# A change to a kernel

A Trainium2 kernel in raw Bass. Each change is traced through the code before it is run; then its result is given, and at the end why.

## The inputs

From the reference program:

~~~python
kernel_name = 'mk_flamingo_gated_d2_seqx_r8_30edf2'
~~~

The reference program's inputs, by name, type and shape:

~~~text
x: float32 [8, 256, 256]
ctx_1024: float32 [8, 64, 128]
g_xattn: float32 [2]
g_ffn: float32 [2]
L0_xattn_Wq: float32 [256, 2048]
L0_xattn_Wk: float32 [128, 2048]
L0_xattn_Wv: float32 [128, 2048]
L0_xattn_Wo: float32 [2048, 256]
L0_xattn_gq: float32 [128]
L0_xattn_gk: float32 [128]
L0_ffn_router_weight: float32 [64, 256]
L0_ffn_e_bias: float32 [64]
L0_ffn_w_gate: float32 [64, 256, 88]
L0_ffn_w_up: float32 [64, 256, 88]
L0_ffn_w_down: float32 [64, 88, 256]
L0_ffn_sh_gate: float32 [256, 88]
L0_ffn_sh_up: float32 [256, 88]
L0_ffn_sh_down: float32 [88, 256]
L1_xattn_Wq: float32 [256, 256]
L1_xattn_bq: float32 [256]
L1_xattn_Wk: float32 [128, 256]
L1_xattn_bk: float32 [256]
L1_xattn_Wv: float32 [128, 256]
L1_xattn_bv: float32 [256]
L1_xattn_Wkv_dca: float32 [128, 512]
L1_xattn_bkv_dca: float32 [512]
L1_xattn_qn_w: float32 [16]
L1_xattn_qn_b: float32 [16]
L1_xattn_kn_w: float32 [16]
L1_xattn_kn_b: float32 [16]
L1_xattn_kn_dca_w: float32 [16]
L1_xattn_kn_dca_b: float32 [16]
L1_xattn_Wo: float32 [256, 256]
L1_xattn_bo: float32 [256]
L1_ffn_gate_weight: float32 [8, 256]
L1_ffn_gate_up_weights: float32 [8, 352, 256]
L1_ffn_down_weights: float32 [8, 256, 176]
L1_ffn_shared_gate_up: float32 [704, 256]
L1_ffn_shared_down: float32 [256, 352]
~~~

## The kernel

This version passes the check below. Parts that the changes do not touch are left out, as marked.

~~~python
from contextlib import ExitStack
import concourse.bass as bass
from concourse import mybir
F32 = mybir.dt.float32
F32R = mybir.dt.float32r
I32 = mybir.dt.int32
ACT = mybir.ActivationFunctionType
ALU = mybir.AluOpType
AX = mybir.AxisListType
P = 128
B, SQ, DIM = 8, 256, 256
SKV, CDIM = 64, 128
# ... lines 13 to 15 left out
NG = NT // G
C = DIM // P
# ... lines 18 to 22 left out
H1, D1, MAIN = 16, 16, 48
QK = G * H1 + H1
E1, F1 = 8, 176
W1 = (E1 + 2) * F1
FC = -(-W1 // P)
# ... lines 28 to 30 left out
class Ring:
    def __init__(self, banks, full, free):
        self.banks, self.full, self.free = banks, full, free
    def end(self):
        return RingEnd(self)
class RingEnd:
    def __init__(self, ring):
        self.ring, self.base, self.even, self.k = ring, 0, 0, 0
    def at(self, before, each=0, i=0):
        assert each % 2 == 0
        self.base, self.even, self.k = before + each * i, before % 2, 0
# ... lines 42 to 50 left out
    def read(self, eng):
        pos, bank = self._take()
        eng.wait_ge(self.ring.full, pos + 1)
        return bank
    def evacuated(self, eng, back=1):
        eng.wait_ge(self.ring.free, self.base + self.k - back + 1)
    def skip(self, n):
        self.k += n
class Chain:
    def __init__(self, eng, sem):
        self.eng, self.sem, self.base, self.k = eng, sem, 0, 0
    def at(self, base):
        self.base, self.k = base, 0
    def add(self, ins):
        ins.then_inc(self.sem, 1)
        self.k += 1
        return self.k
    def wait(self, k=None):
        self.eng.wait_ge(self.sem, self.base + (self.k if k is None else k))
def flamingo(nc, a, out, stages=4):
    with ExitStack() as ctx:
        def sb(name, shape, dt=F32, scope=ctx):
            return scope.enter_context(nc.sbuf_tensor(name, shape, dt))
        def sem(name):
            return ctx.enter_context(nc.semaphore(name))
        bank = [ctx.enter_context(nc.psum_tensor(f"bank{n}", [P, 512], F32)) for n in range(8)]
        q_ring = Ring([bank[0], bank[1]], sem("q_full"), sem("q_free"))
        s_ring = Ring([bank[2], bank[3]], sem("s_full"), sem("s_free"))
        t_ring = Ring([bank[4], bank[5]], sem("t_full"), sem("t_free"))
        o_banks = [bank[6], bank[7]]
# ... lines 81 to 90 left out
        same = ExitStack()
        xnT = sb("xnT", [P, C, G * P], scope=same)
        same.close()
# ... lines 94 to 99 left out
        attnT = sb("attnT", [P, 2, 8, P])
# ... lines 101 to 105 left out
        before = sb("before", [P, 8, 8])
# ... lines 107 to 120 left out
        first = ExitStack()
        loaded = ExitStack()
        wq = sb("wq", [P, C, H0 * D0], scope=loaded)
        loaded.close()
        wq_lo = sb("wq_lo", [P, C, H0 * D0], F32R, scope=first)
        wq_hi = sb("wq_hi", [P, C, H0 * D0], F32R, scope=first)
        wk = sb("wk", [P, H0 * D0], scope=first)
        wvT = sb("wvT", [D0, H0, CDIM], scope=first)
        wo = sb("wo", [P, H0, DIM], scope=first)
        wvo = wo
        ctxK = sb("ctxK", [P, P], scope=first)
        ctxV = sb("ctxV", [P, 2, 3 * SKV], scope=first)
        raw = sb("raw", [P, 2, G, H0 * SKV], scope=first)
        qT = sb("qT", [P, 3, G * P], scope=first)
        xnT_top = sb("xnT_top", [P, C, G * P], F32R, scope=first)
        q2_hi = sb("q2_hi", [P, 3, G * P], F32R, scope=first)
        q2_lo = sb("q2_lo", [P, 3, G * P], F32R, scope=first)
# ... lines 138 to 140 left out
        ksq = attnT[:].rearrange("p b h t -> p (b h) t")
        kstat = sb("kstat", [P, 2, H0], scope=first)
        kT = sb("kT", [P, H0, P], scope=first)
        vw = sb("vw", [P, 2, 8, DIM], scope=first)
        qvar = sb("qvar", [P, G * H0], scope=first)
        rq = sb("rq", [P, G * H0], scope=first)
        first.close()
        rows = ExitStack()
        xw = sb("xw", [P, 2, G, ROW], scope=rows)
        acc_rows = sb("acc_rows", [P, 2, NA, G, DIM], scope=rows)
        keyT = sb("keyT", [P, T // 2], scope=rows)
        rows.close()
        gu_hi = sb("gu_hi", [P, 2 * G * ROW + 2 * NA * G * DIM + T // 2 + 2 * DIM], F32R)[:, 0:C * 5 * 4 * F1].rearrange(
            "p (c e g n) -> p c e g n", c=C, e=5, g=2)
        second = ExitStack()
        sh_g = sb("sh_g", [I0, G * P], scope=second)
        sh_h = sb("sh_h", [I0, G * P], scope=second)
        w_gu = sb("w_gu", [P, 4, 2, C, 2 * I0], scope=second)
        w_dn = sb("w_dn", [I0, 4, 2, DIM], scope=second)
        xg = sb("xg", [P, 4, 2, ROW], scope=second)
        xgT = sb("xgT", [P, 2, 2, C, P], scope=second)
        act_g = sb("act_g", [I0, 2, 2 * P], scope=second)
        act_h = sb("act_h", [I0, 2, 2 * P], scope=second)
        y = sb("y", [P, 4, 2, DIM], scope=second)
        src_now = sb("src_now", [P, 4, 2], I32, scope=second)
        dst_now = sb("dst_now", [P, 4, 2], I32, scope=second)
        second.close()
        loaded = ExitStack()
# ... lines 169 to 175 stand in the diff
        act_v = soft[:].rearrange("p j n -> p (j n)")[:, 0:2 * FC * P].rearrange("p (b n) -> p b n", b=2)
        logits = sb("logits", [P, G * E1])
        rank_t = sb("rank_t", [P, 2, G * E1 * E1])
        gate_s = sb("gate_s", [P, 3, G * E1])
        head_mask = sb("head_mask", [P, 8])
        qk1 = sb("qk1", [P, QK, D1])
        heads = ExitStack()
        qk1_sq = sb("qk1_sq", [P, QK, D1], scope=heads)
        q1T = sb("q1T", [P, C, G * P], scope=heads)
        heads.close()
        xnT_split = sb("xnT_split", [P, QK * D1 + C * G * P], F32R)
        xnT_hi, xnT_lo = (xnT_split[:, n * C * G * P:(n + 1) * C * G * P].rearrange("p (c t) -> p c t", c=C)
# ... lines 188 to 196 stand in the diff
        wkv1 = sb("wkv1", [P, 2, 2 * DIM])
        wo1 = sb("wo1", [P, C, DIM])
        bq1 = sb("bq1", [P, DIM])
        bkv1 = sb("bkv1", [P, 2 * DIM])
        bo1 = sb("bo1", [1, DIM])
        norm_cols = sb("norm_cols", [P, 6])
        w_mean = sb("w_mean", [P, 6, H1])
        table = nc.dram_tensor("table", (T + 1, ROW), F32, kind="Internal").ap()
        acc = [nc.dram_tensor(f"acc{n}", (T + CAP, DIM), F32, kind="Internal").ap() for n in range(NA)]
        const_ready = sem("const_ready")
        ident_zero = sem("ident_zero")
        x_loaded = sem("x_loaded")
        x_rest_loaded = sem("x_rest_loaded")
# ... lines 210 to 256 left out
        w3_loaded = sem("w3_loaded")
        w4_loaded = sem("w4_loaded")
        mask_step = sem("mask_step")
        k1_ready = sem("k1_ready")
        k_blocks_ready = sem("k_blocks_ready")
        w3_centred = sem("w3_centred")
        q1_squared = sem("q1_squared")
        q1_ready = sem("q1_ready")
        c1_full = sem("c1_full")
        c1_ready = sem("c1_ready")
        w_rounded = sem("w_rounded")
        w_split = sem("w_split")
        xn_rounded = sem("xn_rounded")
# ... lines 270 to 275 stand in the diff
        Q_PREP, Q_STEP = 4, 20
        S_PREP, S_STEP = 8, 16
        T_PREP, T_STEP = 8, 16
        T_HEADS = 8
        Q2, S2, T2 = Q_STEP * NG, S_PREP + S_STEP * NG, T_STEP * NG
        QR, SR, TR, TRF = 2, 2, 4, 3
        Q3, S3, T3 = Q2 + QR * NG, S2 + SR * NG, T2 + TR * NG + 1
        NQ = E0 // 8
        Q4, S4, T4 = Q3 + 4 * NQ, S3 + 4 * NQ, T3 + 4 * NQ
        QA, SA, TA = 4, 8, 18
        W3 = 7 + 2 * 2
        TF = 6
        Q5, S5, T5 = Q4 + QA * NG, S4 + SA * NG, T4 + TA * NG
        QM, SM, TM, TMF = 20, 20, 20, 4
        block = ctx.enter_context(nc.Block())
        @block.sync
        def _(sp):
# ... lines 293 to 311 left out
            with sp.Fori(0, NG) as i:
# ... lines 313 to 330 left out
            for b0 in (0, SKV):
                sp.dma_start(bkv1[b0:b0 + MAIN, :], a["L1_bkv_main"].partition_broadcast(MAIN)).then_inc(w3_loaded, 16)
                sp.dma_start(bkv1[b0 + MAIN:b0 + SKV, :], a["L1_xattn_bkv_dca"].partition_broadcast(
                    SKV - MAIN)).then_inc(w3_loaded, 16)
# ... lines 335 to 337 left out
            with sp.Fori(1, NQ) as i:
# ... lines 339 to 349 left out
            def next_context(i):
                sp.wait_ge(t_ring.full, T4 + 1 if i is first_group else T4 + TF + TA * (i - 1) + 1)
                sp.dma_start(ctx_rows[:], ctx_d[(i + 1) * P:(i + 2) * P, :] if i is first_group else
# ... lines 353 to 359 left out
            full = (FC - 1) * P
            sp.dma_start(dn1[:, 0:FC - 1, :], a["L1_down"][0:full, :].rearrange("(f p) n -> p f n", p=P)).then_inc(
                w4_loaded, 16)
            sp.dma_start(dn1[0:W1 - full, FC - 1, :], a["L1_down"][full:W1, :]).then_inc(w4_loaded, 16)
            sp.dma_start(gate1[:], a["L1_gateT"].rearrange("(c p) e -> p c e", p=P)).then_inc(w4_loaded, 16)
            with sp.Fori(1, NG - 1) as i:
# ... lines 366 to 370 left out
        def _(pool):
# ... lines 372 to 374 left out
            pool.memset(before[:], 1.0).then_inc(ident_zero, 1)
# ... lines 376 to 380 left out
            pool.affine_select(out=before[:], in_=before[:], compare_op=ALU.is_gt, fill=0.0,
# ... lines 382 to 384 left out
            def split_squares(i):
                for h in range(H0):
                    pool.wait_ge(q2_ready, H0 * i + h + 1)
                    pool.tensor_tensor(q2_lo[:, h % 3, :], q2[h % 2], q2_hi[:, h % 3, :],
                                       ALU.subtract).then_inc(q2_split, 1)
            with pool.Fori(0, NG) as i:
# ... lines 391 to 397 left out
            def scatter(i, q):
                pool.wait_ge(y_ready, 4 * i + q + 1)
                for e in range(2):
                    if not (i is first_step and q == 0):
# ... lines 402 to 418 left out
            with pool.Fori(1, NQ - 1) as i:
# ... lines 420 to 422 left out
            def key_blocks(i):
                pool.wait_ge(t_ring.free, T4 + TA * i + (TF - 2 if i is first_group else 0))
                for b in range(2):
                    for c in range(C):
                        pool.tensor_tensor(
                            k_blocks[:, b, c], k1T[:, c, b * SKV:(b + 1) * SKV].unsqueeze(1).to_broadcast([P, 8, SKV]),
                            head_mask[:].unsqueeze(2).to_broadcast([P, 8, SKV]), ALU.mult).then_inc(k_blocks_ready, 1)
# ... lines 430 to 433 left out
            pool.affine_select(out=head_mask[:], in_=head_mask[:], compare_op=ALU.is_ge, fill=0.0, base=0,
                               pattern=[[-D1, 8]], channel_multiplier=1).then_inc(mask_step, 1)
            pool.wait_ge(mask_step, 2)
            pool.affine_select(out=head_mask[:], in_=head_mask[:], compare_op=ALU.is_ge, fill=0.0, base=D1 - 1,
                               pattern=[[D1, 8]], channel_multiplier=-1).then_inc(mask_step, 1)
# ... lines 439 to 441 left out
            with pool.Fori(1, NG - 1) as i:
# ... lines 443 to 445 left out
        def _(dve):
            qr = q_ring.end()
# ... lines 448 to 471 left out
            def over_head(v, n=D1):
# ... lines 473 to 486 left out
            def row_apply(i):
                for j in range(G):
                    dve.tensor_scalar(xn[:, j, :], x[:, G * i + j, :], mv[:, j, 0:1], rstd[:, j:j + 1],
                                      ALU.subtract, ALU.mult).then_inc(xn_ready, 1)
# ... lines 491 to 495 left out
            def keys_in():
                for g in range(4):
                    dve.tensor_copy(ksb[:, 4 * g:4 * g + 4, :], qr.read(dve)[:].rearrange(
                        "p (h d) -> p h d", h=4)).then_inc(q_ring.free, 1)
            def key_norm(back):
                qr.evacuated(dve, back)
# ... lines 502 to 509 left out
            def over(v):
                return v.unsqueeze(2).to_broadcast([P, H0, SKV])
            def residual(m, j, i=None, gate=0, one_bank=False):
                dve.wait_ge(o_full, G * m + j + 1)
                i = m if i is None else i
                xj = x[:, G * i + j, :]
                dve.scalar_tensor_tensor(out=xj, in0=o_banks[0 if one_bank else j % 2][:, 0:DIM],
# ... lines 517 to 521 left out
            def softmax_pieces(i, par):
# ... lines 523 to 531 left out
                def shift(j):
                    dve.tensor_tensor(tile(j), tile(j), over(small[:, j, 0, 0:H0]), ALU.subtract).then_inc(shifted, 1)
# ... lines 534 to 540 left out
                def divide(j, before):
                    if before is not None:
                        dve.wait_ge(t_ring.full, before)
# ... lines 544 to 554 left out
            def split_tokens(i):
                dve.wait_ge(xnT_rounded, i + 1)
                dve.tensor_tensor(xnT_rest[:], xnT[:], xnT_top[:], ALU.subtract).then_inc(xnT_ready, 1)
            split_tokens(0)
            for g in range(4):
                dve.wait_ge(wq_rounded, g + 1)
                w = slice(512 * g, 512 * (g + 1))
                dve.tensor_tensor(wq_lo[:, :, w], wq[:, :, w], wq_hi[:, :, w], ALU.subtract).then_inc(wq_split, 1)
            def step(i, first_, last):
# ... lines 564 to 575 left out
                for h in range(H0):
                    dve.tensor_copy(qT[:, h % 3, :], qr.read(dve)[:]).then_inc(q_ring.free, 1)
                    if not first_:
                        run = pieces.get(h, ())
                        for piece, j in zip(run[0::2], run[1::2]):
                            if piece is divide:
# ... lines 582 to 606 left out
            with dve.Fori(1, NG - 1) as i:
# ... lines 608 to 610 left out
            def shared_product(i):
                qr.at(Q2, QR, i)
                for half in range(2):
                    dve.wait_ge(s_ring.free, S2 + SR * i + half + 1)
                    h = slice(half * 2 * P, (half + 1) * 2 * P)
                    dve.tensor_tensor(sh_h[:, h], sh_g[:, h], qr.read(dve)[0:I0, 0:2 * P],
# ... lines 617 to 645 left out
            def rank_below(dst, v, count, t0, t1):
# ... lines 647 to 652 left out
                ch.add(dve.tensor_tensor(r1, r1, before[:].unsqueeze(1).to_broadcast([P, G, 8, 8]), ALU.mult))
# ... lines 654 to 667 left out
            def route(i, last):
# ... lines 669 to 688 left out
                ch.add(dve.tensor_scalar(dup, cnt, 1.5, 1.0, ALU.is_ge, ALU.subtract))
# ... lines 690 to 738 left out
            with dve.Fori(0, NG - 1) as i:
# ... lines 740 to 770 left out
            def experts(i, last):
                qr.at(Q3, 4, i)
                for q in range(4):
# ... lines 774 to 776 left out
                    b = qr.read(dve)
                    dve.tensor_tensor(act_h[:, q % 2, :], act_g[:, q % 2, :], b[0:I0, 0:2 * P],
                                      ALU.mult).then_inc(q_ring.free, 1)
                    if i is not first_step:
# ... lines 781 to 784 left out
                    for e in range(2):
                        dve.tensor_scalar(y[:, q, e, :], o_banks[q % 2][:, e * DIM:(e + 1) * DIM],
# ... lines 787 to 790 left out
            with dve.Fori(1, NQ - 1) as i:
                experts(i, False)
            def centre_weights():
# ... lines 794 to 797 left out
                for n, v in enumerate(heads_of):
                    sl.add(dve.tensor_reduce(w_mean[:, n, :], v, AX.X, ALU.add))
                sl.wait()
                for n, v in enumerate(heads_of):
                    dve.scalar_tensor_tensor(out=v, in0=over_head(w_mean[:, n, :]), scalar=-1.0 / D1, in1=v,
# ... lines 803 to 805 left out
            def project_keys(par):
                b = qr.read(dve)[:].rearrange("p (s h d) -> p s h d", s=2, h=H1)
                bias = bkv1[:].rearrange("p (s h d) -> p s h d", s=2, h=H1)
                def values(o, bt, v_):
                    rows = slice(o * SKV, (o + 1) * SKV)
                    return dve.tensor_tensor(
                        v_blocks[rows, par, bt, :, o, :], v_[rows].rearrange("p (q o) d -> p q o d", o=2)[:, :, o, :],
# ... lines 813 to 816 left out
                b = qr.read(dve)[:, 0:DIM].rearrange("p (h d) -> p h d", h=H1)
                values(0, 1, b)
                values(1, 0, b).then_inc(q_ring.free, 1)
            def project_queries():
                for half in range(2):
                    dve.tensor_tensor(
                        qk1[:, 2 * half * H1:2 * (half + 1) * H1, :].rearrange("p (j h) d -> p j (h d)", j=2),
                        qr.read(dve)[:].rearrange("p (j n) -> p j n", j=2),
                        bq1[:].unsqueeze(1).to_broadcast([P, 2, DIM]), ALU.add).then_inc(q_ring.free, 1)
            def deviation(i):
# ... lines 827 to 829 left out
                ch.add(dve.tensor_scalar(qk1_stat[:, 0, :], qk1_stat[:, 0, :], 1.0 / D1, EPS1, ALU.mult, ALU.add))
# ... lines 831 to 840 left out
            SPANS = ((0, MAIN), (MAIN, SKV))
            def soft_spans(j):
                s_ = soft[:, j, :].rearrange("p (h k) -> p h k", h=H1)
                return [(s_[:, :, lo:hi], hi - lo, slice(n * H1, (n + 1) * H1)) for n, (lo, hi) in enumerate(SPANS)]
            def soft2_front(i, j):
# ... lines 846 to 849 left out
                for v, n, at in soft_spans(j):
                    dve.tensor_tensor(v, v, over_head(small[:, j, 0, at], n), ALU.subtract).then_inc(shifted, 1)
# ... lines 852 to 856 left out
                ch.add(dve.reciprocal(small[:, j, 1, :], small[:, j, 1, :]))
                ch.wait()
                for v, n, at in soft_spans(j):
                    dve.tensor_tensor(v, v, over_head(small[:, j, 1, at], n), ALU.mult).then_inc(attn_ready, 1)
            def context_out(i, j):
                dve.wait_ge(c1_full, G * i + j + 1)
                dve.tensor_copy(c1[:, j % 2, :], o_banks[j % 2][:, 0:DIM]).then_inc(c1_ready, 1)
            def attention_out(i, j):
                dve.wait_ge(o_full, G * (2 * NG + i) + j + 1)
                xj = x[:, G * i + j, :]
                dve.scalar_tensor_tensor(out=xj, in0=o_banks[j % 2][:, DIM:2 * DIM], scalar=gates[:, 1:2], in1=xj,
                                         op0=ALU.mult, op1=ALU.add).then_inc(o_read, 1)
# ... lines 869 to 874 stand in the diff
            def attention(i, norm, last):
                ch.at(ATT_BASE + FRONT_CHAIN + NORMED_CHAIN + ATT_CHAIN * i)
                qr.at(Q4 + QA, QA, i)
                soft2_front(i, 0)
                soft2_front(i, 1)
                soft2_back(i, 0)
                if not last:
                    project_keys((i + 1) % 2)
                soft2_front(i, 2)
                if not last:
                    project_queries()
                soft2_back(i, 1)
# ... lines 887 to 925 left out
            ch.add(dve.memset(v_blocks[:], 0.0))
# ... lines 927 to 946 left out
            normed(1, EPS0)
            for i in range(2, NG):
                add_up(i)
            dve.wait_ge(acc_used, NA * NG)
            assert ch.k == 1 + FRONT_CHAIN + NORMED_CHAIN
            with dve.Fori(0, NG - 2) as i:
                attention(i, i + 2, False)
            attention(NG - 2, 0, False)
            attention(NG - 1, None, True)
            GATE_CHAIN = 5 + 6
            def gating(i):
                t0, t1 = rank_t[:, 0, :], rank_t[:, 1, :]
# ... lines 959 to 965 stand in the diff
                dve.wait_ge(gate_exp, i + 1)
                ch.add(dve.tensor_reduce(sm, by8(lg), AX.X, ALU.add))
                ch.wait()
                ch.add(dve.reciprocal(sm, sm))
                ch.wait()
                ch.add(dve.tensor_tensor(by8(lg), by8(lg), wide_(sm), ALU.mult))
                ch.wait()
# ... lines 973 to 980 stand in the diff
                        at = (2 * p + e) * F1
                        ins = dve.scalar_tensor_tensor(
                            out=act_v[:, j % 2, at:at + F1], in0=sg[:, (j + p) % 2, e * F1:(e + 1) * F1],
# ... lines 984 to 1008 stand in the diff
            MIX_CHAIN = GATE_CHAIN + NORMED_CHAIN
            ch.at(MIX_BASE - GATE_CHAIN - 1)
            ch.add(dve.memset(combine_w[:, :, E1:E1 + 2], 1.0))
# ... lines 1012 to 1018 stand in the diff
        @block.scalar
        def _(act):
            sr, tr, qr = s_ring.end(), t_ring.end(), q_ring.end()
            act.dma_start(gates[:, 0:2], a["g_xattn"].partition_broadcast(P)).then_inc(gates_loaded, 16)
            act.dma_start(gates[:, 2:4], a["g_ffn"].partition_broadcast(P)).then_inc(gates_loaded, 16)
            act.dma_start(gqk[:, 0:1], a["L0_xattn_gq"].unsqueeze(1)).then_inc(gqk_loaded, 16)
            act.dma_start(gqk[:, 1:2], a["L0_xattn_gk"].unsqueeze(1)).then_inc(gqk_loaded, 16)
            act.dma_start(rwT[:], a["L0_ffn_router_weightT"].rearrange("(c p) e -> p c e", p=P)).then_inc(r_loaded, 16)
            act.dma_start(e_bias[:], a["L0_ffn_e_bias"].partition_broadcast(P)).then_inc(r_loaded, 16)
            act.dma_start(sh_gu[:], a["L0_ffn_sh_gu"].rearrange("(c p) e -> p c e", p=P)).then_inc(r_loaded, 16)
            act.dma_start(sh_dn[:], a["L0_ffn_sh_down"]).then_inc(r_loaded, 16)
            def context_in(par):
                act.activation(ctxK[:], tr.read(act)[:, 0:P], ACT.Copy).then_inc(t_ring.free, 1)
                b = tr.read(act)
                act.activation(ctxV[:, par, 0:P], b[:, 0:P], ACT.Copy)
                act.activation(ctxV[:, par, P:P + SKV], b[:, 0:SKV], ACT.Copy).then_inc(t_ring.free, 1)
            def keys_in():
                for g in range(4):
                    act.activation(kT[:, 4 * g:4 * g + 4, :], tr.read(act)[:].rearrange(
                        "p (h k) -> p h k", h=4), ACT.Copy, scale=gscale[:]).then_inc(t_ring.free, 1)
            def values_in():
                for p in range(8):
                    b = sr.read(act)
                    lo = vw[0:SKV, :, p, :]
                    act.activation(lo, b[0:SKV, :].rearrange("p (b n) -> p b n", b=2), ACT.Copy)
                    act.activation(vw[SKV:P, 0, p, :], b[SKV:P, DIM:2 * DIM], ACT.Copy)
                    act.activation(vw[SKV:P, 1, p, :], b[SKV:P, 0:DIM], ACT.Copy).then_inc(s_ring.free, 1)
# ... lines 1046 to 1049 left out
            def attn_out(j):
                for g in range(2):
                    act.activation(attnT[:, j % 2, 4 * g:4 * g + 4, :], tr.read(act)[:].rearrange(
                        "p (h t) -> p h t", h=4), ACT.Copy).then_inc(t_ring.free, 1)
            def tokens_in():
                for c in range(C):
                    b = tr.read(act)
                    act.activation(xnT_top[:, c, :], b[:], ACT.Copy)
                    act.activation(xnT[:, c, :], b[:], ACT.Copy).then_inc(t_ring.free, 1)
                act.drain().then_inc(xnT_rounded, 1)
            def fold_in(half):
                for p in range(4 * half, 4 * half + 4):
                    act.activation(wvo[:, 2 * p:2 * p + 2, :], sr.read(act)[:].rearrange("p (o n) -> p o n", o=2),
                                   ACT.Copy).then_inc(s_ring.free, 1)
# ... lines 1064 to 1069 left out
            for g in range(4):
                w = slice(512 * g, 512 * (g + 1))
                act.activation(wq_hi[:, :, w], wq[:, :, w], ACT.Copy).then_inc(wq_rounded, 1)
# ... lines 1073 to 1075 left out
            def step(i, first_, last):
# ... lines 1077 to 1081 left out
                def scores_out(pair):
                    b = sr.read(act)
                    act.activation(raw[:, i % 2, :, 2 * pair * SKV:2 * (pair + 1) * SKV],
                                   b[:].rearrange("p (j n) -> p j n", j=G), ACT.Copy).then_inc(s_ring.free, 1)
                exps, outs = {2: 0, 3: 1, 8: 2, 12: 3}, {5: 0, 8: 1, 12: 2, 15: 3}
                for h in range(H0):
                    qr.skip(1)
                    qr.evacuated(act)
# ... lines 1090 to 1105 left out
            with act.Fori(1, NG - 1) as i:
                step(i, False, False)
            step(NG - 1, False, True)
            def route_front(i):
                sr.at(S2, SR, i)
                for c in range(C):
                    act.activation(xnT[:, c, :], tr.read(act)[:], ACT.Copy).then_inc(t_ring.free, 1)
                act.wait_ge(table_stored, 16 * i if i is not first_group else 16)
                act.activation(xw[:, i % 2, :, 0:DIM], xn[:], ACT.Copy)
                act.activation(sigs[:, i % 2, :], tr.read(act)[:, 0:G * E0], ACT.Sigmoid).then_inc(t_ring.free, 1)
                if i is not first_group:
                    act.wait_ge(q_ring.free, Q2 + QR * i)
                for half in range(2):
                    act.activation(sh_g[:, half * 2 * P:(half + 1) * 2 * P], sr.read(act)[0:I0, 0:2 * P],
# ... lines 1120 to 1131 left out
            def route(i, half, last):
# ... lines 1133 to 1136 left out
                act.activation(keyT[rows, bass.ds(G * P * (i - half * (NG // 2)), G * P)], tr.read(act)[rows, :],
                               ACT.Copy).then_inc(t_ring.free, 1)
            with act.Fori(0, NG // 2) as i:
                route(i, 0, False)
            with act.Fori(NG // 2, NG - 1) as i:
# ... lines 1142 to 1144 left out
            act.activation(slotsT[:], tr.read(act)[:, 0:E0], ACT.Copy).then_inc(t_ring.free, 1)
            def transposed(q):
                act.activation(xgT[:, q % 2], tr.read(act)[:].rearrange(
                    "p (e c t) -> p e c t", e=2, c=C), ACT.Copy).then_inc(t_ring.free, 1)
            def experts(i, last):
                tr.at(T3 + 1, 4, i)
                sr.at(S3, 4, i)
                for q in range(4):
                    act.activation(act_g[:, q % 2, :], sr.read(act)[0:I0, 0:2 * P],
# ... lines 1154 to 1158 left out
            with act.Fori(0, NQ - 1) as i:
                experts(i, False)
            experts(NQ - 1, True)
            def front(i):
                b = tr.read(act)
                for kind, (lo, hi) in enumerate(((0, MAIN), (MAIN, SKV))):
                    dst = ctx1T[:, kind, :].rearrange("p (b k) -> p b k", b=3)
                    src = b[:, 0:P].rearrange("p (b k) -> p b k", b=2)
                    act.activation(dst[:, 0:2, lo:hi], src[:, :, lo:hi], ACT.Copy)
                    ins = act.activation(dst[:, 2, lo:hi], src[:, 0, lo:hi], ACT.Copy)
                ins.then_inc(t_ring.free, 1)
                for c in range(C):
                    act.activation(xnT[:, c, :], tr.read(act)[:], ACT.Copy).then_inc(t_ring.free, 1)
# ... lines 1172 to 1174 left out
            def keys1_in():
                src = tr.read(act)[:, 0:C * P].rearrange("p (n k) -> p n k", k=SKV)
                dst = k1T[:].rearrange("p c (b k) -> p (c b) k", b=2)
                for n, (lo, hi) in enumerate(((0, MAIN), (MAIN, SKV))):
                    ins = act.activation(dst[:, :, lo:hi], src[:, :, lo:hi], ACT.Identity,
                                         scale=norm_cols[:, 2 + 2 * n:3 + 2 * n], bias=norm_cols[:, 3 + 2 * n:4 + 2 * n])
                ins.then_inc(t_ring.free, 1)
            def queries1_in():
                for c in range(C):
                    act.activation(q1T[:, c, :], tr.read(act)[:], ACT.Identity, scale=norm_cols[:, 0:1],
                                   bias=norm_cols[:, 1:2]).then_inc(t_ring.free, 1)
            def scores_in(i):
                for j in range(G):
                    for c in range(C):
                        act.activation(soft[:, j, c * 512:(c + 1) * 512], sr.read(act)[:], ACT.Copy,
                                       scale=float(D1) ** -0.5).then_inc(s_ring.free, 1)
            def mixture_front():
                for c in range(C):
                    b = tr.read(act)
                    act.activation(xnT_hi[:, c, :], b[:], ACT.Copy)
                    act.activation(xnT[:, c, :], b[:], ACT.Copy).then_inc(t_ring.free, 1)
                act.drain().then_inc(xn_rounded, 1)
                for half in range(2):
                    act.activation(logits[:, half * 2 * E1:(half + 1) * 2 * E1], tr.read(act)[:, 0:2 * E1],
                                   ACT.Copy).then_inc(t_ring.free, 1)
# ... lines 1200 to 1202 left out
            def attention(i, last):
# ... lines 1204 to 1210 left out
                def attn_out(j):
                    for g in range(2):
                        act.activation(attnT[:, j % 2, 4 * g:4 * g + 4, :], tr.read(act)[:].rearrange(
                            "p (h t) -> p h t", h=4), ACT.Copy).then_inc(t_ring.free, 1)
                def context_out(j):
                    act.activation(c1T[:, j % 2], tr.read(act)[:, 0:DIM].rearrange("p (c t) -> p c t", c=C),
                                   ACT.Copy).then_inc(t_ring.free, 1)
                def round_weights(p):
                    act.activation(gu_hi[:, :, p], gu1[:, :, p], ACT.Copy).then_inc(w_rounded, 1)
# ... lines 1220 to 1250 left out
                    scores_in(i + 1)
            act.wait_ge(w3_loaded, 16 * W3)
            act.wait_ge(mask_step, 4)
            sr.at(S4)
            tr.at(T4)
            front(0)
            squares(0)
            keys1_in()
            queries1_in()
            scores_in(0)
            with act.Fori(0, NG - 1) as i:
                attention(i, False)
            attention(NG - 1, True)
# ... lines 1264 to 1294 stand in the diff
        def _(pe):
            qr, sr, tr = q_ring.end(), s_ring.end(), t_ring.end()
            def context_in(m):
                pe.wait_ge(ctx_loaded, 16 * (m + 1))
                for _ in range(2):
                    pe.transpose(tr.fill(pe)[:, 0:P], ctx_rows[:], ident[:]).then_inc(t_ring.full, 1)
            def keys():
                for g in range(4):
                    pe.matmul(qr.fill(pe)[:], ctxK[:], wk[:, 512 * g:512 * (g + 1)],
                              start=True, stop=True).then_inc(q_ring.full, 1)
            def transpose_keys(m):
                pe.wait_ge(kn_ready, m + 1)
                for g in range(4):
# ... lines 1308 to 1321 left out
            def values(par):
                for p in range(8):
                    b = sr.fill(pe)
                    for o in range(2):
                        mm = pe.matmul(b[:, o * DIM:(o + 1) * DIM], ctxV[:, par, o * SKV:o * SKV + P],
                                       wvo[:, 2 * p + o, :], start=True, stop=True)
                    mm.then_inc(s_ring.full, 1)
            def transpose_xn(m):
# ... lines 1330 to 1335 left out
                tr.evacuated(pe)
            pe.wait_ge(const_ready, 2)
            context_in(0)
            tr.evacuated(pe)
# ... lines 1340 to 1353 left out
            def output(i, j):
                tr.evacuated(pe)
                pe.wait_ge(o_read, G * i + j + 2)
                for p in range(8):
                    mm = pe.matmul(o_banks[0][:, 0:DIM], attnT[:, j % 2, p, :], vw[:, j // 2, p, :],
                                   start=(p == 0), stop=(p == 7))
                mm.then_inc(o_full, 1)
            def step(i, first_, last):
# ... lines 1362 to 1368 left out
                def scores(h, done):
                    qr.evacuated(pe, done - h)
                    pe.wait_ge(q2_split, H0 * i + h + 1)
                    place = [(h ^ 1) if j >= 2 else h for j in range(G)]
                    for half in range(2):
                        at, row = slice(half * 2 * P, (half + 1) * 2 * P), place[2 * half]
                        for n, v in enumerate((q2_hi, q2_lo)):
# ... lines 1376 to 1382 left out
                    for j in range(G):
                        at = (2 * j + place[j] % 2) * SKV
                        mm = pe.matmul(s_bank[0][:, at:at + SKV], qT[:, h % 3, j * P:(j + 1) * P],
                                       kT[:, h, (j // 2) * SKV:(j // 2 + 1) * SKV], start=True, stop=True)
# ... lines 1387 to 1389 left out
                for h in range(H0):
# ... lines 1391 to 1395 left out
                    for n, (w, v, c) in enumerate(terms):
# ... lines 1397 to 1425 left out
            def route_front(i):
# ... lines 1427 to 1435 left out
                for half in range(2):
                    for ring, end, o in ((s_ring, sr, 0), (q_ring, qr, I0)):
                        b = end.fill(pe)
# ... lines 1439 to 1450 left out
            def route(i, last):
# ... lines 1452 to 1455 left out
                for j in range(G):
                    pe.wait_ge(o_read, G * (NG + i) + j + 1)
                    pe.matmul(o_banks[j % 2][:, 0:DIM], sh_h[:, j * P:(j + 1) * P], sh_dn[:], start=True,
# ... lines 1459 to 1465 left out
            with pe.Fori(0, NG - 1) as i:
# ... lines 1467 to 1479 left out
            def experts(i, last):
# ... lines 1481 to 1483 left out
                for q in range(4):
                    pe.wait_ge(w_loaded[q], 32 * (i + 1))
                    tr.evacuated(pe)
                    for ring, end, o in ((s_ring, sr, 0), (q_ring, qr, I0)):
                        b = end.fill(pe)
# ... lines 1489 to 1495 left out
                    qr.evacuated(pe)
                    if q < 2:
                        pe.wait_ge(y_ready if i is not first_step else o_read,
                                   4 * i + q - 1 if i is not first_step else 2 + 2 * NT)
                    else:
                        pe.wait_ge(y_ready, 4 * i + q - 1)
                    for e in range(2):
                        mm = pe.matmul(o_banks[q % 2][:, e * DIM:(e + 1) * DIM], act_h[:, q % 2, e * P:(e + 1) * P],
# ... lines 1504 to 1509 left out
            with pe.Fori(1, NQ - 1) as i:
# ... lines 1511 to 1513 left out
            def front(i):
                pe.wait_ge(ctx_loaded, 16 * (NG + i + 1))
                pe.transpose(tr.fill(pe)[:, 0:P], ctx_rows[:], ident[:]).then_inc(t_ring.full, 1)
                if i is not first_group:
                    transpose_xn(2 * NG + i)
                else:
                    tr.evacuated(pe)
                for swapped in range(2):
                    b = qr.fill(pe)[:, 0:DIM] if swapped else qr.fill(pe)[:]
                    for kind in range(2):
                        w = wkv1[:, kind, :]
                        mm = pe.matmul(b, ctx1T[:, kind, swapped * SKV:swapped * SKV + P],
                                       w[:, DIM:2 * DIM] if swapped else w, start=(kind == 0), stop=(kind == 1))
                    mm.then_inc(q_ring.full, 1)
                if i is first_group:
# ... lines 1529 to 1555 left out
            def scores1(i):
                pe.wait_ge(t_ring.free, T4 + TF + TA * i)
                pe.wait_ge(k_blocks_ready, 4 * (i + 1))
                for j in range(G):
                    for c in range(C):
                        pe.matmul(sr.fill(pe)[:], q1T[:, c, j * P:(j + 1) * P],
                                  k_blocks[:, j // 2, c].rearrange("p h k -> p (h k)"), start=True,
# ... lines 1563 to 1573 left out
            def attention(i, last):
# ... lines 1575 to 1592 left out
                def contexts(j):
                    tr.evacuated(pe, tr.k - place["a", j] + 1)
                    pe.wait_ge(o_read, G * (2 * NG + i) + j + 1)
                    for p in range(8):
                        mm = pe.matmul(o_banks[j % 2][:, 32 * p:32 * (p + 1)], attnT[:, j % 2, p, :],
                                       v_blocks[:, i % 2, j // 2, p].rearrange("p o d -> p (o d)"), start=True,
                                       stop=True)
                    mm.then_inc(c1_full, 1)
                def transpose_context(j):
                    pe.wait_ge(c1_ready, G * i + j + 1)
                    b = tr.fill(pe)
                    for c in range(C):
                        mm = pe.transpose(b[:, c * P:(c + 1) * P], c1[:, j % 2, c * P:(c + 1) * P], ident[:])
                    mm.then_inc(t_ring.full, 1)
                    place["c", j] = tr.k
                def output(j):
                    tr.evacuated(pe, tr.k - place["c", j] + 1)
                    b = o_banks[j % 2][:, DIM:2 * DIM]
# ... lines 1611 to 1637 left out
            pe.wait_ge(w3_centred, 6)
            qr.at(Q4)
            sr.at(S4)
            tr.at(T4)
            front(0)
            project_queries()
            keys1(0)
            queries1(0)
            scores1(0)
            with pe.Fori(0, NG - 1) as i:
                attention(i, False)
            attention(NG - 1, True)
            def mixture(i, last):
# ... lines 1651 to 1658 stand in the diff
                                (xnT_hi, gu_hi), (xnT_hi, gu_lo), (xnT_lo, gu_hi))]
                            for n, (v, w, c) in enumerate(terms):
# ... lines 1661 to 1697 stand in the diff
        "L0_xattn_gq", "L0_xattn_gk", "L0_ffn_e_bias", "L0_ffn_w_down", "L0_ffn_sh_down",
        "L1_xattn_Wq", "L1_xattn_bq",
        "L1_xattn_Wkv_dca", "L1_xattn_bkv_dca", "L1_xattn_Wo", "L1_xattn_bo"]
def kernel(**inputs):
    import numpy as np
    import concourse.bacc as bacc
    from concourse.bass_utils import run_bass_kernel_spmd as run
    nc = bacc.Bacc("TRN2", target_bir_lowering=False, num_devices=1)
    arrays, args = {}, {}
    laid_out = {name: inputs[name] for name in _INS}
    laid_out["L0_xattn_WvT"] = np.asarray(inputs["L0_xattn_Wv"]).reshape(CDIM, H0, D0).transpose(2, 1, 0)
    laid_out["L0_ffn_router_weightT"] = np.asarray(inputs["L0_ffn_router_weight"]).T
    laid_out["L0_ffn_w_gu"] = np.concatenate([inputs["L0_ffn_w_gate"], inputs["L0_ffn_w_up"]], axis=2)
# ... lines 1711 to 1715 left out
    down = np.asarray(inputs["L1_ffn_down_weights"]).transpose(0, 2, 1).reshape(E1 * F1, DIM)
    laid_out["L1_down"] = np.concatenate([down, np.asarray(inputs["L1_ffn_shared_down"]).T], axis=0)
    for name, parts in (("L1_kv_main", ("L1_xattn_Wk", "L1_xattn_Wv")), ("L1_bkv_main", ("L1_xattn_bk", "L1_xattn_bv"))):
        kv = np.concatenate([np.asarray(inputs[p]) for p in parts], axis=-1)
        laid_out[name] = kv.reshape(-1, H1, 2, D1).transpose(0, 2, 1, 3).reshape(kv.shape)
    laid_out["L1_norm_cols"] = np.stack([np.tile(np.asarray(inputs["L1_xattn_" + n]), P // D1) for n in (
# ... lines 1722 to 1731 left out
~~~

## The check

Each version is built for the chip and then run in the instruction-level simulator with its race detector on. The run must end, and the outputs must be finite and agree with the reference within bounds. A version can fail by a data race, a semaphore race, a deadlock, NaN or inf, wrong values, a read of memory that it has not written, or a refusal by the build. The simulator fills memory that was never written with NaN and refuses most reads of bytes that still belong to an earlier tile.

## Change 1, to the kernel above

~~~diff
--- before.py
+++ after.py
@@ -169,7 +169,12 @@
         gu1 = sb("gu1", [P, C, 5, 2, 2 * F1], scope=loaded)
         loaded.close()
         gu_lo = sb("gu_lo", [P, C, 5, 2, 2 * F1], F32R)
-        dn1 = sb("dn1", [P, FC, DIM])
+        loaded = ExitStack()
+        dn1 = sb("dn1", [P, FC, DIM], scope=loaded)
+        loaded.close()
+        dn_lo = sb("dn_lo", [P, FC, DIM], F32R)
+        actT_hi = sb("actT_hi", [P, FC, P], F32R)
+        actT_lo = sb("actT_lo", [P, FC, P], F32R)
         gate1 = sb("gate1", [P, C, E1])
         sg = sb("sg", [P, 2, 2 * F1])
         combine_w = sb("combine_w", [P, G, E1 + 2])
@@ -188,9 +193,12 @@
                           for n in range(2))
         qk1_stat = sb("qk1_stat", [P, 2, QK])
         k1T = sb("k1T", [P, C, P])
-        k_blocks = sb("k_blocks", [P, 2, C, 8, SKV])
-        v_blocks = sb("v_blocks", [P, 2, 2, 8, 2, D1])
-        c1 = sb("c1", [P, 2, DIM])
+        context = ExitStack()
+        k_blocks = sb("k_blocks", [P, 2, C, 8, SKV], scope=context)
+        v_blocks = sb("v_blocks", [P, 2, 2, 8, 2, D1], scope=context)
+        c1 = sb("c1", [P, 2, DIM], scope=context)
+        context.close()
+        dn_hi = sb("dn_hi", [P, FC, DIM], F32R)
         c1T = sb("c1T", [P, 2, C, P])
         ctx1T = sb("ctx1T", [P, 2, 3 * SKV])
         wq1 = sb("wq1", [P, C, DIM])
@@ -270,6 +278,9 @@
         xn_split = sem("xn_split")
         gate_shifted = sem("gate_shifted")
         gate_exp = sem("gate_exp")
+        dn_rounded = sem("dn_rounded")
+        dn_split = sem("dn_split")
+        act_rounded = sem("act_rounded")
         x_d = a["x"].rearrange("b t d -> (b t) d").rearrange("(n p) d -> p n d", p=P)
         out_d = out.rearrange("b t d -> (b t) d").rearrange("(n p) d -> p n d", p=P)
         ctx_d = a["ctx_1024"].rearrange("b s c -> (b s) c")
@@ -869,6 +880,13 @@
             def split_weights(p):
                 dve.wait_ge(w_rounded, p + 1)
                 dve.tensor_tensor(gu_lo[:, :, p], gu1[:, :, p], gu_hi[:, :, p], ALU.subtract).then_inc(w_split, 1)
+            LAST = W1 - (FC - 1) * P
+            def split_down():
+                dve.wait_ge(dn_rounded, 1)
+                dve.tensor_tensor(dn_lo[:, 0:FC - 1], dn1[:, 0:FC - 1], dn_hi[:, 0:FC - 1], ALU.subtract).then_inc(
+                    dn_split, 1)
+                dve.tensor_tensor(dn_lo[0:LAST, FC - 1], dn1[0:LAST, FC - 1], dn_hi[0:LAST, FC - 1],
+                                  ALU.subtract).then_inc(dn_split, 1)
             def split_xn(i):
                 dve.wait_ge(xn_rounded, i + 1)
                 dve.tensor_tensor(xnT_lo, xnT[:], xnT_hi, ALU.subtract).then_inc(xn_split, 1)
@@ -959,7 +977,7 @@
                 lg, mx, sm = gate_s[:, 0, :], gate_s[:, 1, 0:G], gate_s[:, 2, 0:G]
                 def wide_(v):
                     return v.unsqueeze(2).to_broadcast([P, G, E1])
-                dve.wait_ge(t_ring.free, T5 + TMF - 8 + TM * i)
+                dve.wait_ge(t_ring.free, T5 + TMF - 4 + TM * i)
                 ch.add(dve.tensor_reduce(mx, by8(logits[:]), AX.X, ALU.max))
                 ch.wait()
                 dve.tensor_tensor(by8(lg), by8(logits[:]), wide_(mx), ALU.subtract).then_inc(gate_shifted, 1)
@@ -973,8 +991,22 @@
                 rank_below(gate_s[:, 1, :], by8(lg), 2, t0, t1)
                 ch.add(dve.tensor_tensor(combine_w[:, :, 0:E1], by8(lg), by8(gate_s[:, 1, :]), ALU.mult))
                 ch.wait()
-            def products(i, j):
+            def split_products(i, j, groups):
+                for g in groups:
+                    n = min(4, FC - 4 * g)
+                    dve.wait_ge(act_rounded, 16 * i + 4 * j + g + 1)
+                    b = tr.read(dve)
+                    whole = n if g < 3 else n - 1
+                    ins = dve.tensor_tensor(actT_lo[:, 4 * g:4 * g + whole, :], b[:, 0:whole * P].rearrange(
+                        "p (f t) -> p f t", f=whole), actT_hi[:, 4 * g:4 * g + whole, :], ALU.subtract)
+                    if whole < n:
+                        ins = dve.tensor_tensor(actT_lo[0:LAST, FC - 1, :], b[0:LAST, whole * P:n * P],
+                                                actT_hi[0:LAST, FC - 1, :], ALU.subtract)
+                    ins.then_inc(t_ring.free, 1)
+            def products(i, j, before=None):
                 for p in range(5):
+                    if before is not None and p in (2, 4):
+                        split_products(i, before, (0, 1) if p == 2 else (2, 3))
                     dve.wait_ge(s_ring.free, S5 + SM * i + 5 * j + p + 1)
                     b = qr.read(dve)
                     for e in range(2):
@@ -984,25 +1016,31 @@
                             scalar=combine_w[:, j, 2 * p + e:2 * p + e + 1], in1=b[:, e * F1:(e + 1) * F1],
                             op0=ALU.mult, op1=ALU.mult)
                     ins.then_inc(q_ring.free, 1)
+            tr = t_ring.end()
             def mixture(i, last):
                 ch.at(MIX_BASE + MIX_CHAIN * i)
                 qr.at(Q5, QM, i)
+                tr.at(T5 + TMF, TM, i)
                 products(i, 0)
+                if i is first_mixture:
+                    split_down()
                 if not last:
                     row_stats(i + 1)
-                products(i, 1)
+                products(i, 1, 0)
                 if not last:
                     row_roots(EPS0)
                 residual(3 * NG + i, 0, i, 3)
                 if not last:
                     row_apply(i + 1)
-                products(i, 2)
+                products(i, 2, 1)
                 residual(3 * NG + i, 1, i, 3)
-                products(i, 3)
-                if not last:
+                products(i, 3, 2)
+                if not last:
+                    tr.skip(TMF)
                     split_xn(i + 1)
                     gating(i + 1)
                 residual(3 * NG + i, 2, i, 3)
+                split_products(i, 3, range(4))
                 residual(3 * NG + i, 3, i, 3)
                 assert last or ch.k == MIX_CHAIN, ch.k
             MIX_BASE = ATT_BASE + ATT_CHAIN * NG + NORMED_CHAIN + 1 + GATE_CHAIN
@@ -1012,7 +1050,9 @@
             ch.wait()
             gating(0)
             dve.wait_ge(o_read, 2 + 3 * NT)
-            with dve.Fori(0, NG - 1) as i:
+            first_mixture = 0
+            mixture(0, False)
+            with dve.Fori(1, NG - 1) as i:
                 mixture(i, False)
             mixture(NG - 1, True)
             dve.drain().then_inc(x_done, 1)
@@ -1264,31 +1304,41 @@
             def mixture(i, last):
                 sr.at(S5, SM, i)
                 tr.at(T5 + TMF, TM, i)
-                def silu(j):
+                def silu(j, before=None):
                     for p in range(5):
+                        if before is not None and p in (2, 4):
+                            act_out(before, (0, 1) if p == 2 else (2, 3))
                         b = sr.read(act)
                         act.wait_ge(q_ring.free, Q5 + QM * i + 5 * j + p - 1)
                         act.activation(sg[:, (j + p) % 2, :], b[:, 0:2 * F1], ACT.Silu).then_inc(s_ring.free, 1)
-                def act_out(j):
-                    for g in range(4):
+                def round_down():
+                    act.activation(dn_hi[:, 0:FC - 1], dn1[:, 0:FC - 1], ACT.Copy)
+                    act.activation(dn_hi[0:LAST, FC - 1], dn1[0:LAST, FC - 1], ACT.Copy).then_inc(dn_rounded, 1)
+                def act_out(j, groups):
+                    for g in groups:
                         n = min(4, FC - 4 * g)
-                        act.activation(attn_flat[:, 4 * g:4 * g + n, :], tr.read(act)[:, 0:n * P].rearrange(
-                            "p (f t) -> p f t", f=n), ACT.Copy).then_inc(t_ring.free, 1)
+                        b = tr.read(act)
+                        whole = n if g < 3 else n - 1
+                        ins = act.activation(actT_hi[:, 4 * g:4 * g + whole, :], b[:, 0:whole * P].rearrange(
+                            "p (f t) -> p f t", f=whole), ACT.Copy)
+                        if whole < n:
+                            ins = act.activation(actT_hi[0:LAST, FC - 1, :], b[0:LAST, whole * P:n * P], ACT.Copy)
+                        ins.then_inc(act_rounded, 1)
                 silu(0)
-                silu(1)
-                act_out(0)
-                silu(2)
-                act_out(1)
-                silu(3)
+                if i is first_mixture:
+                    round_down()
+                silu(1, 0)
+                silu(2, 1)
+                silu(3, 2)
                 if not last:
                     mixture_front()
-                act_out(2)
-                if not last:
                     gate_exponential(i + 1)
-                act_out(3)
-            attn_flat = attnT[:].rearrange("p b f t -> p (b f) t")
+                act_out(3, range(4))
+            LAST = W1 - (FC - 1) * P
             gate_exponential(0)
-            with act.Fori(0, NG - 1) as i:
+            first_mixture = 0
+            mixture(0, False)
+            with act.Fori(1, NG - 1) as i:
                 mixture(i, False)
             mixture(NG - 1, True)
         @block.tensor
@@ -1651,8 +1701,10 @@
                 qr.at(Q5, QM, i)
                 sr.at(S5, SM, i)
                 tr.at(T5 + TMF, TM, i)
-                def gates_ups(j):
+                def gates_ups(j, before=None):
                     for p in range(5):
+                        if before is not None and p in (2, 4):
+                            turn(before, (0, 1) if p == 2 else (2, 3))
                         for o, (ring, end) in enumerate(((s_ring, sr), (q_ring, qr))):
                             b = end.fill(pe)
                             terms = [(v, w, c) for c in range(C) for v, w in (
@@ -1661,37 +1713,46 @@
                                 mm = pe.matmul(b[:, 0:2 * F1], v[:, c, j * P:(j + 1) * P], w[:, c, p, o, :],
                                                start=(n == 0), stop=(n == len(terms) - 1))
                             mm.then_inc(ring.full, 1)
-                def down(j):
+                def turn(j, groups):
                     pe.wait_ge(q_ring.free, Q5 + QM * i + 5 * (j + 1))
-                    for g in range(4):
+                    for g in groups:
                         b = tr.fill(pe)
                         for f in range(4 * g, min(4 * g + 4, FC)):
                             n = min(P, W1 - f * P)
                             mm = pe.transpose(b[0:n, (f % 4) * P:(f % 4 + 1) * P],
                                               act_v[:, j % 2, f * P:f * P + n], ident[:])
                         mm.then_inc(t_ring.full, 1)
+                    turned[j] = tr.k
+                turned = {}
+                def down(j):
                     pe.wait_ge(o_read, G * (3 * NG + i) + j + 1)
                     for f in range(FC):
                         n = min(P, W1 - f * P)
                         if f % 4 == 0:
-                            tr.evacuated(pe, 4 - f // 4)
-                        mm = pe.matmul(o_banks[j % 2][:, 0:DIM], attn_flat[0:n, f, :], dn1[0:n, f, :],
-                                       start=(f == 0), stop=(f == FC - 1))
+                            tr.evacuated(pe, tr.k - turned[j] + 4 - f // 4)
+                        for k, (v, w) in enumerate(((actT_hi, dn_hi), (actT_hi, dn_lo), (actT_lo, dn_hi))):
+                            mm = pe.matmul(o_banks[j % 2][:, 0:DIM], v[0:n, f, :], w[0:n, f, :],
+                                           start=(f == 0 and k == 0), stop=(f == FC - 1 and k == 2))
                     mm.then_inc(o_full, 1)
                 pe.wait_ge(xn_split, i + 1)
                 gates_ups(0)
-                gates_ups(1)
+                gates_ups(1, 0)
+                if i is first_mixture:
+                    pe.wait_ge(dn_split, 2)
                 down(0)
-                gates_ups(2)
+                gates_ups(2, 1)
                 down(1)
-                gates_ups(3)
-                if not last:
+                gates_ups(3, 2)
+                if not last:
+                    tr.evacuated(pe)
                     mixture_front(i + 1)
                 down(2)
+                turn(3, range(4))
                 down(3)
-            attn_flat = attnT[:].rearrange("p b f t -> p (b f) t")
+            first_mixture = 0
             pe.wait_ge(w_split, 5)
-            with pe.Fori(0, NG - 1) as i:
+            mixture(0, False)
+            with pe.Fori(1, NG - 1) as i:
                 mixture(i, False)
             mixture(NG - 1, True)
 _INS = ["x", "ctx_1024", "g_xattn", "g_ffn", "L0_xattn_Wq", "L0_xattn_Wk", "L0_xattn_Wo",
~~~

### Trace

1. Hunks in order.
- Allocation: `dn1` goes into a closed scope, so `dn_lo` takes its bytes. `actT_hi` and `actT_lo` ([P, FC, P], F32R) are new. `k_blocks`, `v_blocks` and `c1` go into a closed scope, and `dn_hi` follows on their bytes.
- Semaphores: `dn_rounded`, `dn_split` and `act_rounded` are added.
- Vector: `split_down`, `split_products`, a new end `tr`, the gating threshold changed from -8 to -4, and the first mixture peeled.
- Scalar: `round_down`, and `act_out` writes `actT_hi` and signals `act_rounded` instead of `t_ring.free`.
- Tensor: `turn` is split from `down`, three matmuls run per block, and an extra `tr.evacuated(pe)` precedes the front.

2. Shapes. W1 = 10 * 176 = 1760, so FC = 14 and LAST = 1760 - 1664 = 96. `dn1` holds 14 * 256 = 3584 floats, as does `dn_lo`. The `context` scope holds 2*2*8*64 = 2048, 2*2*8*2*16 = 1024 and 2*256 = 512, which is 3584 floats and exactly the size of `dn_hi`. The net growth is the two `actT` tensors, 7168 bytes each, or 14 KiB. Many allocations are left out, so the total cannot be formed. Tensors after `dn1` move up; the ordering of early loads against `first` buffers is in left-out lines.

3. Does `dn_hi` overwrite live `k_blocks`, `v_blocks` or `c1`? `round_down` follows `silu(0)` on Scalar, whose `sr.read` waits for tile 0's gate matmuls. Tensor issues these after `attention(NG - 1, True)`, behind its last reads of all three, and matmuls complete in program order, as the Trainium skill says under TensorE. The writers (Vector for `v_blocks` and `c1`, Pool for `k_blocks`) were waited on by Tensor through `c1_ready` and `k_blocks_ready`. The overlay is safe.

4. Is `dn1` loaded when Scalar reads it? The wait on `w4_loaded` is in left-out lines. The old Tensor code read `dn1` in `down(0)`, and the printed mixture has no such wait, so Tensor already had that order before `gates_ups(0)`, through an earlier wait or `w_split`. Scalar inherits it through `s_ring.full`. Rows 96 to 127 of block 13 are never loaded; `dn_hi[0:LAST, FC - 1]` and the subtract on 0:LAST stay off them, and `down` uses n = 96.

5. `split_down` subtracts in place, `dn_lo` over `dn1`. It waits `dn_rounded`, signalled by the second of two in-order Scalar copies. Element addresses coincide, and `tensor_tensor` has no two-port mode, so no half runs ahead. Tensor waits `dn_split` 2 before `down(0)`.

6. Ring positions in a mixture, relative to T5 + 4 + 20i. Tensor: turn 0 at 0..3, turn 1 at 4..7, turn 2 at 8..11, front at 12..15, turn 3 at 16..19. Scalar: `silu(1, 0)`, `silu(2, 1)` and `silu(3, 2)` read 12, `mixture_front` 4, `act_out(3, ...)` 4. Vector: 12 reads, `tr.skip(TMF)`, then 4. In the last mixture there is no front and no skip, and turn 3 sits at 12..15 on all three. They agree.

7. `t_ring.free` now has two incrementers. Can an increment stand in for a missing one? At the change from turn 2 (Vector) to front (Scalar), fill 13 would need count 12, and Scalar's release of 12 could replace Vector's of 11. The added `tr.evacuated(pe)` waits for base + 12 first, which removes that. From front to turn 3, Vector releases 16 only after `act_rounded`, which Scalar signals after its release of 15 in its strict FIFO. Into the first mixture the same holds: Vector's first release follows Scalar's `act_rounded`, hence the last attention releases.

8. Gating. `gating(i + 1)` waits T5 + 4 + 20(i+1) - 4, that is base_i + 16: Vector's own 12 plus the front's 4. Turn 3 comes later on Vector, so nothing else fills the count, and logits are written. For `gating(0)` the threshold rises from T5 - 4 to T5, a later point in the same releases. Vector has by then finished `attention(NG - 1, ...)`, including all `attention_out`, whose outputs needed every attention transpose evacuated. It is reached.

9. Cycle check at tile 1. Tensor fills p = 0, 1, then turn 0 groups 0, 1 after `q_ring.free` 5, which Vector reaches at the end of `products(0)`. Scalar runs silu p = 0, 1, then `act_out`; Vector runs products p = 0, 1, then the split. Tensor's p = 2, 3 need releases of p = 0, 1, already ahead of the splits. At p = 4, group 2 needs group 0 released, done at Vector's p = 2. Between tiles 0 and 1, `split_down` waits `dn_rounded`, which Scalar issues after `silu(0)` and whose inputs do not depend on later Vector work.

10. Cycle check at the end. Tensor goes `gates_ups(3, 2)`, evacuated, front, `down(2)`, turn 3, `down(3)`. Scalar goes front, `gate_exponential`, `act_out(3)`. Vector goes `split_xn`, gating, residual 2, split 3, residual 3. Gating needs the front and the exponential, neither of which needs anything after gating. `down(2)` comes before residual 2. Progress holds.

11. `actT_hi` is single-buffered. Scalar rewrites it for tile 1 only after turn 1's `t_ring.full`, which Tensor issues in `gates_ups(2, 1)`, after `down(0)`. Tile 2 follows `down(1)`, tile 3 follows `down(2)`, and the next trip's tile 0 follows `down(3)`. `actT_lo` is behind `act_rounded`. The read-before-write question is settled for every tile.

12. `down` waits. For tile 2 with a front, tr.k = 16 and turned = 12, so back = 8, 7, 6, 5 gives base + 9..12. For tile 0, back = 4..1 gives 1..4. Each release follows Vector's write of `actT_lo`, which itself follows `actT_hi`. For g = 3, n = 2 and whole = 1: block 12 whole, block 13 on 96 partitions, matching `v[0:n, f, :]`.

13. PSUM sharing. Scalar reads a t bank, Vector reads it after `act_rounded`, Tensor refills after the release, so no two engines meet in a bank. The subtract has one PSUM input. All matmul operand pairs are F32R, like `(xnT_hi, gu_hi)`; the first carries start, and only block 13, k = 2 carries stop. hi*hi + hi*lo + lo*hi loses only lo*lo.

14. `act_v` reuse: `products(2)` rewrites half 0 after tile 2's first q fill, which follows turn 0. In the next trip `products(1)` follows turn 3. The `act_rounded` thresholds 16i + 4j + g + 1 match 16 signals per trip, with trip 0 peeled. `i is first_mixture` holds only for the literal 0, so the down split runs once on all three engines.

15. Forecast: no fault is found in the printed lines. The riskiest new access is the mixed release of `t_ring` banks around the front, closed by `tr.evacuated(pe)` before `mixture_front(i + 1)`. The 14 KiB of growth stays the open doubt. A pass is expected.

Verdict before the run: it passes the check (chance of passing: 80 in 100).

### Result

The version passed the check. It also gave the right result on a Trainium2 chip.

## Why change 1 passed

A near version failed with a semaphore race:

~~~text
SemaphoreRace: Activation (I-5155) increments semaphore 105:t_free from 201 to 202 and is not ordered after PE (I-8802)'s wait for it >= 201, which can be met by DVE (I-3301) (incremented it to 201) and also by this update: on hardware the wait may pass after either.
~~~

From that version to this one:

~~~diff
--- before.py
+++ after.py
@@ -978,5 +978,5 @@
                 def wide_(v):
                     return v.unsqueeze(2).to_broadcast([P, G, E1])
-                dve.wait_ge(t_ring.free, T5 + TMF - 8 + TM * i)
+                dve.wait_ge(t_ring.free, T5 + TMF - 4 + TM * i)
                 ch.add(dve.tensor_reduce(mx, by8(logits[:]), AX.X, ALU.max))
                 ch.wait()
@@ -1745,4 +1745,5 @@
                 gates_ups(3, 2)
                 if not last:
+                    tr.evacuated(pe)
                     mixture_front(i + 1)
                 down(2)
~~~

The easiest place to break is the hand-over of `t_ring.free`. Before the change every printed mixture release came from Scalar. Now `split_products` makes Vector release the turns, while `mixture_front` is still released by Scalar.

Relative to the trip's base, turns 0 to 2 take positions 0 to 11 and the front 12 to 15. With two banks, the fill of position 12 waits for base + 11 and that of 13 for base + 12. Without a further wait, Scalar may release position 12 before Vector releases 11, and either can be the increment that reaches base + 12. The near version's message says this: PE's wait for 201 "can be met by DVE" and also by Activation. That 201 is base + 12 is likely; the message names no position.

`tr.evacuated(pe)` makes Tensor wait for base + 12 before filling any front bank. Scalar cannot release a bank not yet filled, so Vector's twelve releases alone meet it. The deciding rule is that, where every increment adds 1 as here, one which a wait did not count must be ordered after that wait or after the increments it counted; the message shows one that is ordered after neither.

The other differing line moves gating to base + 16. The old constant gives base + 12, now reached by Vector's own releases before `logits` is rewritten; that hazard is not in the message, and alone it was not run.

After the front, `act_rounded` puts Vector's next release behind Scalar's release of position 15, the sixteenth of the trip.

The trace in hindsight. Step 7 decided it: it names the Vector-to-Scalar switch, the wanted count of base + 12 and the closing `tr.evacuated(pe)`, and the near version's message shows the race that line prevents. Step 8 correctly gives base + 16 as Vector's 12 plus the front's 4.

Step 2's space total and step 4's `w4_loaded` wait rested on left-out lines; the pass settles that the build fits and that the checker found no fault in that read. Step 8 shows that `gating(0)` is reached, and its later threshold keeps what T5 - 4 covered: the starting version passed with T5 - 4, the releases up to there are unchanged, and Vector's own releases come only after `gating(0)`. Where the first front stands among the last attention's transposes is not printed.

To carry over. When a change gives one ring's free semaphore a second releasing engine, check at each switch of releaser that every increment which a wait does not count is ordered after that wait or after the increments it counts, and recompute constants that count releases for fills that have moved.
